# A change to a kernel

A Trainium2 kernel in Tile. Each change is traced through the code before it is run; then its result is given, and at the end why.

## The inputs

The reference program's inputs, by name, type and shape:

~~~text
x: float32 [2, 1024, 256]
cond_2048: float32 [2, 512]
cond_1024: float32 [2, 256]
mask_BxS_ik0: int32 [2, 1024]
mask_BxS_ff1: float32 [2, 1024]
L0_cond_ln_g: float32 [256]
L0_cond_ln_b: float32 [256]
L0_cond_ada_w: float32 [768, 512]
L0_cond_ada_b: float32 [768]
L0_cond_in_proj_w: float32 [1024, 256]
L0_cond_conv_w: float32 [512, 4]
L0_cond_conv_b: float32 [512]
L0_cond_x_proj_w: float32 [96, 512]
L0_cond_dt_proj_w: float32 [512, 64]
L0_cond_dt_proj_b: float32 [512]
L0_cond_A_log: float32 [512, 16]
L0_cond_D_param: float32 [512]
L0_cond_out_proj_w: float32 [256, 512]
L1_cond_norm1_g: float32 [256]
L1_cond_norm1_b: float32 [256]
L1_cond_norm2_g: float32 [256]
L1_cond_norm2_b: float32 [256]
L1_cond_Wx: float32 [512, 256]
L1_cond_bx: float32 [512]
L1_cond_Wz: float32 [512, 256]
L1_cond_bz: float32 [512]
L1_cond_Wf: float32 [256, 512]
L1_cond_bf: float32 [256]
L1_cond_Wada: float32 [768, 512]
L1_cond_bada: float32 [768]
L1_cond_Wc1: float32 [512, 512]
L1_cond_bc1: float32 [512]
L1_cond_Wc2: float32 [512, 512]
L1_cond_bc2: float32 [512]
L1_cond_Wdbc1: float32 [96, 512]
L1_cond_Wdt1: float32 [512, 64]
L1_cond_bdt1: float32 [512]
L1_cond_Alog1: float32 [512, 16]
L1_cond_Dp1: float32 [512]
L1_cond_Wdbc2: float32 [96, 512]
L1_cond_Wdt2: float32 [512, 64]
L1_cond_bdt2: float32 [512]
L1_cond_Alog2: float32 [512, 16]
L1_cond_Dp2: float32 [512]
L2_cond_norm_scale: float32 [256]
L2_cond_norm_bias: float32 [256]
L2_cond_Wq: float32 [256, 256]
L2_cond_bq: float32 [256]
L2_cond_Wk: float32 [256, 256]
L2_cond_bk: float32 [256]
L2_cond_Wv: float32 [256, 256]
L2_cond_bv: float32 [256]
L2_cond_film_emb_W: float32 [512, 512]
L2_cond_film_emb_b: float32 [512]
L2_cond_film_norm_scale: float32 [256]
L2_cond_film_norm_bias: float32 [256]
L2_cond_film_out_W: float32 [256, 256]
L2_cond_film_out_b: float32 [256]
L3_cond_norm_w: float32 [256]
L3_cond_norm_b: float32 [256]
L3_cond_q_w: float32 [256, 256]
L3_cond_q_b: float32 [256]
L3_cond_k_w: float32 [256, 256]
L3_cond_k_b: float32 [256]
L3_cond_v_w: float32 [256, 256]
L3_cond_v_b: float32 [256]
L3_cond_emb_w: float32 [512, 512]
L3_cond_emb_b: float32 [512]
L3_cond_sb_norm_w: float32 [256]
L3_cond_sb_norm_b: float32 [256]
L3_cond_out_w: float32 [256, 256]
L3_cond_out_b: float32 [256]
~~~

## The kernel

This version passes the check below. Parts that the changes do not touch are left out, as marked.

~~~python
from contextlib import ExitStack
import concourse.bass as bass
import concourse.tile as tile
from concourse import mybir
from concourse._compat import with_exitstack
from concourse.bass import ts
from concourse.bass_utils import run_bass_kernel_spmd
from concourse.masks import make_identity
F32 = mybir.dt.float32
I32 = mybir.dt.int32
AF = mybir.ActivationFunctionType
ALU = mybir.AluOpType
AX = mybir.AxisListType
B, T, D, DI, N, R = 2, 1024, 256, 512, 16, 64
H, DH = 16, 16
P = 128
NT = T // P
NS, DS = 4, 32
# ... lines 19 to 25 stand in the diff
    ("ln_g0", 2), ("ln_b0", 2), ("ada_b0", 4), ("conv_w", 16), ("conv_b", 4),
    ("dt_b0", 4), ("D0", 4), ("Alog0", 64),
    ("n2g", 2), ("n2b", 2), ("bx", 4), ("bz", 4), ("bc1", 4), ("bc2", 4),
    ("dt_b1", 4), ("dt_b2", 4), ("D1", 4), ("D2", 4), ("Alog1", 64), ("Alog2", 64),
    ("ng2", 2), ("nb2", 2), ("bk2", 2), ("emb_b2", 4), ("fg2", 2), ("fb2", 2),
    ("ng3", 2), ("nb3", 2), ("bq3", 4), ("bk3", 4), ("emb_b3", 4), ("fg3", 2), ("fb3", 2),
    ("mask3", 16),
):
    _COLS[_name] = (_NCOLS, _n)
    _NCOLS += _n
_ROWS = {n: i for i, n in enumerate(("bf1", "bq2", "bv2", "bo2", "bv3", "bo3"))}
@with_exitstack
def kernel_body(ctx: ExitStack, tc: tile.TileContext, a: dict, out: bass.AP):
# ... lines 39 to 58 stand in the diff
        return dram.tile(list(shape), F32, tag=name, name=name)
    work = [0]
    def mm(o, w, x, **kw):
        work[0] += x.shape[-1]
        nc.tensor.matmul(o, w, x, **kw)
    def flip(o, x):
        work[0] += P // 2
        nc.tensor.transpose(o, x, ident)
    cols = const.tile([P, _NCOLS], F32, tag="cols", name="cols")
    nc.sync.dma_start(cols, a["cols"])
    cT = const.tile([P, 4, B], F32, tag="cT", name="cT")
    nc.sync.dma_start(cT, a["condT"])
    mcol_i = const.tile([P, B * NT], I32, tag="mcol_i", name="mcol_i")
    nc.sync.dma_start(mcol_i, a["mask_i_cols"])
    ident = const.tile([P, P], F32, tag="ident", name="ident")
    make_identity(nc, ident)
# ... lines 75 to 80 left out
    blk = const.tile([P, P], F32, tag="blk", name="blk")
    nc.gpsimd.memset(blk, 1.0)
    blk3 = blk.rearrange("p (j i) -> p j i", i=DH)
    nc.gpsimd.affine_select(
        out=blk3, in_=blk3, compare_op=ALU.is_ge, fill=0.0, base=0,
        pattern=[[-DH, 8], [0, DH]], channel_multiplier=1,
    )
    nc.gpsimd.affine_select(
        out=blk3, in_=blk3, compare_op=ALU.is_ge, fill=0.0, base=DH - 1,
        pattern=[[DH, 8], [0, DH]], channel_multiplier=-1,
    )
    sel = const.tile([1, P], F32, tag="sel", name="sel")
# ... lines 93 to 98 left out
    def col(name, i=0, n=1):
        at, size = _COLS[name]
        assert i + n <= size
        return cols[:, at + i : at + i + n]
    def row(name):
        t = small.tile([1, D], F32, tag="row", name="row", bufs=1)
        nc.sync.dma_start(t, a["rows"][:, ts(_ROWS[name], D)])
        return t
# ... lines 107 to 112 left out
    sc = const.tile([P, 4, B], F32, tag="sc", name="sc")
    nc.scalar.activation(sc, cT, AF.Silu)
    def small_t(shape, tag, bufs=2):
        return small.tile(list(shape), F32, tag=tag, name=tag, bufs=bufs)
    def load_k(name, width):
        tiles = []
# ... lines 119 to 125 left out
        ps = bank()
# ... lines 127 to 139 left out
        ps = bank()
# ... lines 141 to 162 left out
    def cond_first():
        w = load_k("ada_w0", 2 * D)
        cond["aff0"] = affine(cond_cols(w, "ada_b0", 4), 2, 0, "ln_g0", "ln_b0", "aff0")
        def gates():
            scb = spread_cond()
            brow, w = abuf((1, D)), abuf((P, 4, D))
# ... lines 169 to 174 left out
            for b in range(B):
                cond["gate0"].append(
# ... lines 177 to 180 left out
    def cond_later():
        scb = spread_cond()
        brow = abuf((1, 3 * D))
        nc.sync.dma_start(brow, a["ada_row1"])
        w = load_k("ada_w1", 3 * D)
        g1 = abuf((P, 2, D))
        nc.sync.dma_start(g1[:, 0, :], a["norm1_g"].partition_broadcast(P))
        nc.sync.dma_start(g1[:, 1, :], a["norm1_b"].partition_broadcast(P))
        yield
        for b in range(B):
            o = cond_rows(w, scb, brow, 0, b, f"shift1_{b}")
            yield
# ... lines 193 to 199 stand in the diff
            nc.gpsimd.tensor_tensor(s, s, g1[:, 0, :], ALU.mult)
            cond["s1"].append(s)
            cond["o1"].append(o)
            yield
        for i in (2, 3):
            w = load_k(f"emb_w{i}", 2 * D)
            cond[f"aff{i}"] = affine(
# ... lines 207 to 215 stand in the diff
        nc.sync.dma_start(t, a[name])
        return t
    def positions(src, i):
        return src[ts(i, 512), :].rearrange("(t p) d -> p t d", p=P)
    def pipe(*pairs):
        last = None
# ... lines 222 to 227 stand in the diff
        yield
    def stats(src):
        mv = small_t((P, 4, 2), "mv", 4)
        for j in range(4):
            st = small_t((P, 6), "st", 4)
            nc.vector.bn_stats(st, src[:, j, :])
            nc.vector.bn_aggr(mv[:, j, :], st)
        return mv
    def root(mv):
        r = small_t((P, 4), "rstd", 4)
        nc.scalar.activation(r, mv[:, :, 1], AF.Ln, bias=eps)
        nc.scalar.activation(r, r, AF.Exp, scale=-0.5)
        return r
    def refine(mv, r):
        q = small_t((P, 4), "newt", 4)
        nc.vector.scalar_tensor_tensor(q, mv[:, :, 1], EPS, r, ALU.add, ALU.mult)
        nc.vector.tensor_tensor(q, q, r, ALU.mult)
        nc.vector.tensor_scalar(q, q, -0.5, 1.5, ALU.mult, ALU.add)
        nc.vector.tensor_tensor(r, r, q, ALU.mult)
        nc.vector.scalar_tensor_tensor(q, mv[:, :, 0], -1.0, r, ALU.mult, ALU.mult)
        return q
    def scaled(src, r, q):
        o = abuf((P, 4, D))
        for j in range(4):
            nc.scalar.activation(
                o[:, j, :], src[:, j, :], AF.Identity,
                bias=q[:, j : j + 1], scale=r[:, j : j + 1],
            )
        return o
    def normed(src, res):
        mvs = []
        for t in src:
            mvs.append(stats(t))
            yield
        rs = [root(mv) for mv in mvs]
        yield
        qs = [refine(mv, r) for mv, r in zip(mvs, rs)]
        yield
# ... lines 266 to 285 stand in the diff
        for k in range(n):
            mm(
                ps, w[:, k, wat + m * P : wat + (m + 1) * P], src[k][:, ts(ch, 512)],
# ... lines 289 to 297 stand in the diff
                res.append(abuf())
            kw = {} if bias is None else {"bias": bias(m)}
            nc.scalar.activation(res[-1][:, ts(ch, 512)], ps, AF.Identity, **kw)
        def leave(m):
            if func is AF.Silu:
                silu(res[-1])
            if to is not None:
                nc.sync.dma_start(to[ts(m, P), :], res[-1])
            if not keep:
                res.pop()
            if count is not None:
                count.append(m)
        ps = project(w, wat, src, 0, 0)
        yield
        for m in range(4):
            take(m, 0, ps)
            ps = project(w, wat, src, m, 1)
            yield
            take(m, 1, ps)
            if m < 3:
                ps = project(w, wat, src, m + 1, 0)
            if func is AF.Silu:
# ... lines 320 to 322 left out
    def by_position(w, src, t2, bias=None):
        ps = bank().rearrange("p (t d) -> p t d", t=2)
        n = len(src)
        for i in range(2):
            for k in range(n):
                mm(
                    ps[:, i, :], src[k][:, ts(2 * t2 + i, P)], w[:, k, :],
                    start=(k == 0), stop=(bias is None and k == n - 1),
                )
            if bias is not None:
                mm(ps[:, i, :], ones, bias, start=False, stop=True)
# ... lines 334 to 347 stand in the diff
        return t
    def ssm_inputs(key, u, w_xp, w_dt, dt_b, st):
        dbl = abuf((R + 2 * N, T))
        def low(ch):
            ps = bank()
            for k in range(4):
                mm(
                    ps[: R + 2 * N, :], w_xp[:, k, :], u[k][:, ts(ch, 512)],
# ... lines 356 to 358 left out
        def take(ch, ps):
            nc.scalar.copy(dbl[:, ts(ch, 512)], ps[: R + 2 * N, :])
        yield from pipe(*(
            (lambda ch=ch: low(ch), lambda ps, ch=ch: take(ch, ps)) for ch in range(2)
        ))
        st["bc"] = dbuf((2 * N, T), f"bc_{key}")
        nc.sync.dma_start(st["bc"], dbl[R : R + 2 * N, :])
        st["dt"] = dbuf((2, DI, T), f"dt_{key}")
        def high(d, ch):
            ps = bank()
            mm(ps, w_dt[:, ts(d, P)], dbl[:R, ts(ch, 512)], start=True, stop=True)
            return ps
        def parts(d, ch, ps, dt, dtu):
            nc.scalar.activation(dt[:, ts(ch, 512)], ps, AF.Abs, bias=col(dt_b, d))
            nc.scalar.activation(dtu[:, ts(ch, 512)], ps, AF.Relu, bias=col(dt_b, d))
        ps = high(0, 0)
        yield
        for d in range(4):
            dt, dtu = abuf(), abuf()
# ... lines 378 to 392 left out
    def layer0(b, st):
# ... lines 394 to 400 left out
        xn = [abuf() for _ in range(2)]
# ... lines 402 to 436 left out
    def layer1(b, x0, st1, st2):
        mz = []
        xn = []
# ... lines 440 to 448 left out
        def first():
            while not written[b]:
                yield 2 * T
            xt = [abuf((P, 4, D)) for _ in range(2)]
            for i in range(2):
                nc.sync.dma_start(xt[i], positions(x0, i))
            w_xz = weight("xz_w", 2, 2 * DI)
            st1["x"] = dbuf((T, D), f"x1{b}")
            yield 2 * T
            skip = []
            yield from normed(xt, skip)
            for v in skip:
                nc.vector.tensor_tensor(v, v, twice(cond["s1"][b], 4), ALU.mult)
                nc.gpsimd.tensor_tensor(v, v, twice(cond["o1"][b], 4), ALU.add)
                yield
            o = []
            yield from normed(skip, o)
            for i, v in enumerate(skip):
                nc.gpsimd.tensor_tensor(v, v, twice(cond["gate1"][b], 4), ALU.mult)
                nc.gpsimd.tensor_tensor(xt[i], xt[i], v, ALU.add)
                nc.sync.dma_start(positions(st1["x"], i), xt[i])
                yield
            xn.extend(abuf() for _ in range(2))
            yield from channels(
                o, xn, AF.Identity, lambda c: col("n2g", c), lambda c: col("n2b", c)
            )
            yield from projected(
                w_xz, DI, xn, AF.Identity, lambda m: col("bz", m), mz
            )
            st2["g"] = dbuf((DI, T), f"g1{b}")
            yield from projected(
                w_xz, 0, xn, AF.Silu, lambda m: col("bx", m), [], False, st2["g"], st2["gates"]
# ... lines 481 to 487 stand in the diff
            xr = small_t((P, 2, D), "xr")
            nc.sync.dma_start(xr, part(src, t2))
# ... lines 490 to 501 stand in the diff
    class Behind:
        def __init__(self):
            self.queue = []
            self.credit = 0
        def add(self, *steps):
            self.queue.extend(steps)
        def first(self, steps):
            self.queue.insert(0, steps)
        def step(self):
            while self.queue:
# ... lines 512 to 518 stand in the diff
        def slot(self, columns):
            self.credit = min(self.credit + columns, 2 * T)
            while self.queue and self.credit > 0:
                self.credit -= self.step()
        def until(self, done):
            while not done():
                assert self.queue
                self.step()
    behind = Behind()
    class Scan:
        def __init__(self, key, nA, Dp, rev, gate, add=None):
            self.st = {"key": key, "have": [], "gates": []}
            self.nA, self.Dp, self.rev, self.gate, self.add = nA, Dp, rev, gate, add
            self.bc = [[None] * NK, [None] * NK]
            self.sp, self.ys, self.rest, self.res = {}, {}, {}, []
        def load_bc(self, k):
            for w in range(2):
                t = bcp.tile([P, T], F32, tag="bc", name="bc")
                at = w * N + k * NS
                nc.sync.dma_start(
                    t,
                    self.st["bc"][at : at + NS, :].unsqueeze(0).to_broadcast([DS, NS, T]),
                )
                self.bc[w][k] = t
        def load_spread(self, c, w):
            behind.until(lambda: len(self.st["have"]) > c // 4)
            t = spread.tile([P, T], F32, tag=f"sp{w}", name=f"sp{w}")
            nc.sync.dma_start(
                t,
                self.st["dt"][w, c * DS : (c + 1) * DS, :]
                .unsqueeze(1).to_broadcast([DS, NS, T]),
            )
            self.sp[c, w] = t
        def load_rest(self, d):
            srcs = {"u": self.st["u"]}
            if self.add is not None:
                srcs["y"] = self.add.st["y"]
# ... lines 556 to 566 left out
        def decay(self, c, k):
            dA = wide("dA")
            at = c * NK + k
# ... lines 570 to 575 left out
        def tile(self, c, k, dA, e):
            far = k % 2 == 1 and c % 2 == 0
            h = e if far else dA
            if self.rev:
                nc.vector.tensor_tensor_scan(
                    h[:, ::-1], dA[:, ::-1], e[:, ::-1], 0.0, ALU.mult, ALU.add
                )
            else:
                nc.vector.tensor_tensor_scan(h, dA, e, 0.0, ALU.mult, ALU.add)
            eng = nc.gpsimd if far else nc.vector
            eng.tensor_tensor(e, h, self.bc[1][k], ALU.mult)
# ... lines 587 to 599 left out
        def fold(self, d, cp, k, es):
            for ch in range(2):
                for j, e in enumerate(es):
                    at = (2 * cp + j) * DS
# ... lines 604 to 607 left out
        def finish(self, d):
            t = yp.tile([P, T], F32, tag="y", name="y")
            if self.gate:
                nc.vector.tensor_tensor(t, self.ys[d], self.rest[d]["g"], ALU.mult)
                self.res.append(t)
            else:
                if d == 0:
                    self.st["y"] = dbuf((DI, T), f"y_{self.st['key']}")
                nc.scalar.copy(t, self.ys[d])
                nc.sync.dma_start(self.st["y"][ts(d, P), :], t)
    def chain(scans, rates, after):
# ... lines 619 to 622 left out
        made = {"decay": {}, "inputs": {}}
        def ahead(n, kind):
# ... lines 625 to 632 left out
        def following(p):
            q = p - pairs[p][3] + NK
            if q < len(pairs):
                i, d, cp, _ = pairs[q]
# ... lines 637 to 650 left out
        for p, (i, d, cp, k) in enumerate(pairs):
# ... lines 652 to 662 left out
            ahead(2 * p + 2, "inputs")
            if k == 2 and nxt:
                nxt[0].load_spread(nxt[1] + 1, 1)
            ahead(2 * p + 1, "decay")
            if p:
                fold(p - 1)
            first = cp == 0 and k == 0
            ended = first and p and ((i, d - 1) if d else (i - 1, 3))
            if ended and not scans[ended[0]].gate:
                scans[ended[0]].finish(ended[1])
            behind.slot(rates[i])
            s.tile(4 * d + 2 * cp, k, made["decay"].pop(2 * p), made["inputs"][2 * p])
            if ended:
                if scans[ended[0]].gate:
                    scans[ended[0]].finish(ended[1])
# ... lines 678 to 681 left out
            ahead(2 * p + 2, "decay")
            if k == 2 and nxt:
                nxt[0].load_spread(nxt[1] + 1, 0)
            ahead(2 * p + 3, "inputs")
            behind.slot(rates[i])
            s.tile(4 * d + 2 * cp + 1, k, made["decay"].pop(2 * p + 1), made["inputs"][2 * p + 1])
            if final and i + 1 < len(scans):
                scans[i + 1].load_bc(k)
# ... lines 690 to 798 stand in the diff
                rq[:, ts(t2, 2), :].rearrange("p t h -> p (t h)").unsqueeze(2)
# ... lines 800 to 908 stand in the diff
        s20 = Scan("20", negA[2], "D2", True, True, s10)
        s11 = Scan("11", negA[1], "D1", False, False)
        s21 = Scan("21", negA[2], "D2", True, True, s11)
        p00, p01 = layer0(0, s00.st), layer0(1, s01.st)
        p10, p20 = layer1(0, x0[0], s10.st, s20.st)
        p11, p21 = layer1(1, x0[1], s11.st, s21.st)
        later = cond_later()
        def out0(b, y):
            yield from residual(
                y, weight("out_w0", 4, D), None, cond["gate0"][b], a["x"][b], x0[b]
            )
            written[b] = True
        def out1(b, x1, y):
            yield from residual(
                y, weight("f_w", 4, D), row("bf1"), cond["gate1"][b], x1, x2[b]
            )
        behind.add(p00)
# ... lines 926 to 931 stand in the diff
            [
                lambda: behind.first(out0(0, s00.res)),
# ... lines 934 to 958 stand in the diff
    def cols(v):
        return v.reshape(-1, P).T
    def cols2(v):
        return v.reshape(-1, P, v.shape[1]).transpose(1, 0, 2).reshape(P, -1)
    def states(v):
        o = v.reshape(DI // DS, DS, NK, NS).transpose(1, 3, 0, 2)
        return o.reshape(P, -1)
    def heads(v, const_at=None):
        o = np.zeros((*v.shape[:-1], H, 32), v.dtype)
        o[..., :DH] = v.reshape(*v.shape[:-1], H, DH)
        if const_at is not None:
            o[..., const_at] = 1.0
        return o.reshape(*v.shape[:-1], H * 32)
    by_name = {
# ... lines 973 to 983 left out
        "ng2": cols(f["L2_cond_norm_scale"]), "nb2": cols(f["L2_cond_norm_bias"]),
        "bk2": cols(f["L2_cond_bk"]), "emb_b2": cols(f["L2_cond_film_emb_b"]),
        "fg2": cols(f["L2_cond_film_norm_scale"]), "fb2": cols(f["L2_cond_film_norm_bias"]),
        "ng3": cols(f["L3_cond_norm_w"]), "nb3": cols(f["L3_cond_norm_b"]),
        "bq3": cols(heads(f["L3_cond_q_b"], 17)), "bk3": cols(heads(f["L3_cond_k_b"], 16)),
# ... lines 989 to 1035 left out
~~~

## The check

Each version is built for the chip and then run in the instruction-level simulator with its race detector on. The run must end, and the outputs must be finite and agree with the reference within bounds. A version can fail by a data race, a semaphore race, a deadlock, NaN or inf, wrong values, a read of memory that it has not written, or a refusal by the build. The simulator fills memory that was never written with NaN and refuses most reads of bytes that still belong to an earlier tile. Tile gives a tile its slot at its first write; tiles of one tag take their slots in the order in which the code first writes them, while other ready work may be reordered; a deadlock over slots is found when the kernel is built.

## Change 1, to the kernel above

~~~diff
--- before.py
+++ after.py
@@ -19,7 +19,8 @@
 NK = N // NS
 EPS = 1e-5
 NEG = -1e30
-RATES = (1350, 1250, 700, 950, 760, 800)
+RATES = (1350, 1250, 700, 950, 800, 1400)
+RATES3 = (520, 400)
 _COLS = {}
 _NCOLS = 0
 for _name, _n in (
@@ -39,20 +40,22 @@
     nc = tc.nc
     const = ctx.enter_context(tc.tile_pool(name="const", bufs=1))
     wp = ctx.enter_context(tc.tile_pool(name="wp", bufs=1))
-    act = ctx.enter_context(tc.tile_pool(name="act", bufs=13))
+    act = ctx.enter_context(tc.tile_pool(name="act", bufs=14))
     hbp = ctx.enter_context(tc.tile_pool(name="hbp", bufs=6))
     small = ctx.enter_context(tc.tile_pool(name="small", bufs=2))
     dram = ctx.enter_context(tc.tile_pool(name="dram", bufs=1, space=bass.MemoryType.DRAM))
-    psC = ctx.enter_context(tc.tile_pool(name="psC", bufs=2, space=bass.MemoryType.PSUM))
     home = [act]
-    def abuf(shape=(P, T), dtype=F32):
-        return home[0].tile(list(shape), dtype, tag="act", name="act_t")
-    wides = []
-    def wide(tag="wide"):
-        bufs = {"dA": 2, "ys": 1, "wide": 3}[tag]
-        return wides[-1].tile([P, T], F32, tag=tag, name=f"{tag}_t", bufs=bufs)
-    def bank():
-        return psC.tile([P, 512], F32, tag="bank", name="bank_t")
+    def abuf(shape=(P, T), dtype=F32, pool=None):
+        return (pool or home[0]).tile(list(shape), dtype, tag="act", name="act_t")
+    psum = []
+    def wide(tag):
+        bufs = {"dA": 2, "ys": 1}[tag]
+        return psum[-1].tile([P, T], F32, tag=tag, name=f"{tag}_t", bufs=bufs)
+    def bank(tag=None):
+        tag = tag or mode["bank"]
+        return psum[-1].tile([P, 512], F32, tag=tag, name=f"{tag}_t", bufs=banks[tag])
+    banks = {"bank": 2, "av": 1, "sc": 6}
+    mode = {"bank": "bank", "part": False, "least": 640}
     def hb():
         return hbp.tile([P, T], F32, tag="hb", name="hb_t")
     def dbuf(shape, name):
@@ -193,7 +196,7 @@
             s = cond_rows(w, scb, brow, D, b, f"scale1_{b}")
             yield
             cond["gate1"].append(cond_rows(w, scb, brow, 2 * D, b, f"gate1_{b}"))
-            t = small_t((P, D), "t")
+            t = small_t((P, 2, D), "t2", 1)[:, 0, :]
             nc.gpsimd.tensor_scalar(s, s, 1.0, None, ALU.add)
             nc.gpsimd.tensor_tensor(t, s, g1[:, 1, :], ALU.mult)
             nc.gpsimd.tensor_tensor(o, o, t, ALU.add)
@@ -207,9 +210,11 @@
                 cond_cols(w, f"emb_b{i}", 4), 0, 2, f"fg{i}", f"fb{i}", f"aff{i}"
             )
             yield
-    def weight(name, k, width):
+    def weight(name, k, width, at=0):
         t = wp.tile([P, k, width], F32, tag=f"w{k * width}", name=f"w_{name}")
-        nc.sync.dma_start(t, a[name].rearrange("(k p) m -> p k m", p=P))
+        nc.sync.dma_start(
+            t, a[name].rearrange("(k p) m -> p k m", p=P)[:, :, at : at + width]
+        )
         return t
     def weight64(name):
         t = wp.tile([R, DI], F32, tag="dt", name=f"w_{name}")
@@ -222,6 +227,8 @@
         for make, use in pairs:
             if last is not None:
                 last[0](last[1])
+                if mode["part"]:
+                    yield
             last = (use, make())
             yield
         last[0](last[1])
@@ -266,20 +273,28 @@
         for t, r, q in zip(src, rs, qs):
             res.append(scaled(t, r, q))
             yield
-    def channels(src, dst, func, scale, bias):
+    def silu(t):
+        nc.scalar.activation(t, t, AF.Silu)
+        nc.scalar.preload_act_table_set("natural_log_exp_and_others")
+    def channels(src, dst, func, scale, bias, halves=(0, 1)):
         def turn(i, c):
             ps = bank()
             for j in range(4):
-                flip(ps[:, ts(j, P)], src[i][:, j, ts(c, P)])
+                flip(ps[:, ts(j, P)], src[halves.index(i)][:, j, ts(c, P)])
             return ps
         def take(i, c, ps):
             nc.scalar.activation(
-                dst[c][:, ts(i, 512)], ps, func, bias=bias(c), scale=scale(c)
-            )
-        return pipe(*(
+                dst[c][:, ts(i, 512)], ps, AF.Identity, bias=bias(c), scale=scale(c)
+            )
+        yield from pipe(*(
             (lambda i=i, c=c: turn(i, c), lambda ps, i=i, c=c: take(i, c, ps))
-            for i in range(2) for c in range(2)
+            for i in halves for c in range(2)
         ))
+        if func is AF.Silu:
+            done = slice(512 * halves[0], 512 * halves[-1] + 512)
+            nc.scalar.activation(dst[0][:, done], dst[0][:, done], func)
+            silu(dst[1][:, done])
+            yield
     def project(w, wat, src, m, ch):
         ps = bank()
         n = len(src)
@@ -289,9 +304,6 @@
                 start=(k == 0), stop=(k == n - 1),
             )
         return ps
-    def silu(t):
-        nc.scalar.activation(t, t, AF.Silu)
-        nc.scalar.preload_act_table_set("natural_log_exp_and_others")
     def projected(w, wat, src, func, bias, res, keep=True, to=None, count=None):
         def take(m, ch, ps):
             if ch == 0:
@@ -334,14 +346,6 @@
         return ps
     def twice(v, n=2):
         return v.unsqueeze(1).to_broadcast([P, n, D])
-    def heads4(w, src):
-        pair = [wide() for _ in range(2)]
-        for j in range(4):
-            r = slice(32 * j, 32 * j + 32)
-            nc.tensor.matmul(
-                pair[j // 2][:, ts(j % 2, 512)], w(r), src(r), start=True, stop=True
-            )
-        return pair
     def diag(v, name):
         t = small_t((P, P), name, 1 if name != "dgD" else 2)
         nc.gpsimd.tensor_scalar(t, ident, v, None, ALU.mult)
@@ -481,7 +485,7 @@
             )
             yield from one_way(1, st1)
         return first(), one_way(2, st2)
-    def residual(y, w, bias, gate, src, dst):
+    def residual(y, w, bias, gate, src, dst, t2s=range(NT // 2)):
         def part(v, t2):
             return v[ts(t2, 2 * P), :].rearrange("(t p) d -> p t d", p=P)
         def make(t2):
@@ -490,12 +494,15 @@
             return xr, by_position(w, y, t2, bias)
         def use(t2, v):
             xr, ps = v
-            t = small_t((P, 2, D), "t2")
-            nc.vector.tensor_tensor(t, ps, twice(gate), ALU.mult)
-            nc.gpsimd.tensor_tensor(xr, xr, t, ALU.add)
+            if gate is None:
+                nc.vector.tensor_tensor(xr, xr, ps, ALU.add)
+            else:
+                t = small_t((P, 2, D), "t2", 1)
+                nc.vector.tensor_tensor(t, ps, twice(gate), ALU.mult)
+                nc.gpsimd.tensor_tensor(xr, xr, t, ALU.add)
             nc.sync.dma_start(part(dst, t2), xr)
         return pipe(*(
-            (lambda t2=t2: make(t2), lambda v, t2=t2: use(t2, v)) for t2 in range(NT // 2)
+            (lambda t2=t2: make(t2), lambda v, t2=t2: use(t2, v)) for t2 in t2s
         ))
     x0 = [dbuf((T, D), f"x0{b}") for b in range(B)]
     written = [False] * B
@@ -512,7 +519,7 @@
                 at = work[0]
                 try:
                     least = next(self.queue[0])
-                    return max(work[0] - at, least or 640)
+                    return max(work[0] - at, least or mode["least"])
                 except StopIteration:
                     self.queue.pop(0)
             return 0
@@ -690,109 +697,133 @@
         fold(len(pairs) - 1)
         scans[-1].finish(3)
         after[-1]()
-    def run(steps):
-        for _ in steps:
-            pass
-    def stylize(b, xb, y, aff, w_o, bias, last):
+    def stylize(b, y, aff, w_o, bias, src, dst, halves=(0, 1)):
         s, o = cond[aff]
+        yn = []
+        yield from normed(y, yn)
+        y.clear()
         hT = [abuf() for _ in range(2)]
-        yn = []
-        run(normed(y, yn))
-        run(channels(
-            yn, hT, AF.Silu, lambda c: s[:, c, b : b + 1], lambda c: o[:, c, b : b + 1]
-        ))
-        for t2 in range(NT // 2):
-            ps = by_position(w_o, hT, t2, bias)
-            xs = xb[t2 // 2][:, ts(t2 % 2, 2), :]
-            nc.vector.tensor_tensor(xs, xs, ps, ALU.add)
-            if last:
-                nc.sync.dma_start(
-                    out[b, ts(t2, 2 * P), :].rearrange("(t p) d -> p t d", p=P), xs
-                )
-    def normed_channels(xb, g, bias):
-        xn = [abuf() for _ in range(2)]
+        yield from channels(
+            yn, hT, AF.Silu, lambda c: s[:, c, b : b + 1], lambda c: o[:, c, b : b + 1], halves
+        )
+        yield from residual(
+            hT, w_o, bias, None, src, dst, range(2 * halves[0], 2 * halves[-1] + 2)
+        )
+    def normed_channels(src, g, bias, xn):
+        xb = [abuf((P, 4, D)) for _ in range(2)]
+        for i in range(2):
+            nc.sync.dma_start(xb[i], positions(src, i))
+        yield 2 * T
         o = []
-        run(normed(xb, o))
-        run(channels(o, xn, AF.Identity, lambda c: col(g, c), lambda c: col(bias, c)))
-        return xn
-    def layer2(b, xb, w2):
-        xn = normed_channels(xb, "ng2", "nb2")
-        mneg_i = abuf((P, T), I32)
+        yield from normed(xb, o)
+        xn.extend(abuf() for _ in range(2))
+        yield from channels(o, xn, AF.Identity, lambda c: col(g, c), lambda c: col(bias, c))
+    def layer2(b, src, dst):
+        w2 = weight("w2", 2, 4 * D)
+        xn = []
+        yield from normed_channels(src, "ng2", "nb2", xn)
+        mneg_i, mneg = abuf((P, T), I32), abuf()
         nc.sync.dma_start(mneg_i, a["mask_i"][b].partition_broadcast(P))
-        mneg = abuf()
+        yield 2 * T
         nc.vector.tensor_scalar(mneg, mneg_i, 1.0, NEG, ALU.is_equal, ALU.mult)
         kp = [abuf((P, 4, D)) for _ in range(2)]
         for c in range(2):
             kT = abuf()
-            for ch in range(2):
+            def masked(ch, ps):
                 nc.vector.scalar_tensor_tensor(
-                    kT[:, ts(ch, 512)], project(w2, D, xn, c, ch), col("bk2", c),
-                    mneg[:, ts(ch, 512)], ALU.add, ALU.add,
-                )
-            mx = small.tile([P, 1], F32, tag="kmx", name="kmx")
+                    kT[:, ts(ch, 512)], ps, col("bk2", c), mneg[:, ts(ch, 512)],
+                    ALU.add, ALU.add,
+                )
+            yield from pipe(*(
+                (lambda ch=ch: project(w2, D, xn, c, ch), lambda ps, ch=ch: masked(ch, ps))
+                for ch in range(2)
+            ))
+            mx = small_t((P, 1), "kmx")
             nc.vector.tensor_reduce(mx, kT, AX.X, ALU.max, negate=True)
-            sm = small.tile([P, 1], F32, tag="ksm", name="ksm")
+            yield
+            sm = small_t((P, 1), "ksm")
             nc.scalar.activation(kT, kT, AF.Exp, bias=mx, accum_out=sm)
+            yield
             nc.vector.reciprocal(sm, sm)
             nc.vector.tensor_scalar(kT, kT, sm, None, ALU.mult)
-            for i in range(2):
+            yield
+            def turned(i):
                 ps = bank()
                 for j in range(4):
-                    nc.tensor.transpose(ps[:, ts(j, P)], kT[:, ts(4 * i + j, P)], ident)
-                nc.scalar.copy(
-                    kp[i][:, :, ts(c, P)], ps.rearrange("p (t d) -> p t d", t=4)
-                )
+                    flip(ps[:, ts(j, P)], kT[:, ts(4 * i + j, P)])
+                return ps
+            def put(i, ps):
+                nc.scalar.copy(kp[i][:, :, ts(c, P)], ps.rearrange("p (t d) -> p t d", t=4))
+            yield from pipe(*(
+                (lambda i=i: turned(i), lambda ps, i=i: put(i, ps)) for i in range(2)
+            ))
         r_bv2 = row("bv2")
         vp = [abuf((P, 4, D)) for _ in range(2)]
-        for t2 in range(NT // 2):
-            ps = by_position(w2[:, :, 2 * D : 3 * D], xn, t2, r_bv2)
+        def kept(t2, ps):
             for i in range(2):
                 t = 2 * t2 + i
                 nc.vector.tensor_scalar(
                     vp[t // 4][:, t % 4, :], ps[:, i, :],
                     keep[:, b * NT + t : b * NT + t + 1], None, ALU.mult,
                 )
+        yield from pipe(*(
+            (lambda t2=t2: by_position(w2[:, :, 2 * D : 3 * D], xn, t2, r_bv2),
+             lambda ps, t2=t2: kept(t2, ps))
+            for t2 in range(NT // 2)
+        ))
         r_bq2 = row("bq2")
         qT = [abuf() for _ in range(2)]
-        rq = small.tile([P, NT, H], F32, tag="rq", name="rq")
+        rq = small.tile([P, NT, H], F32, tag="rq", name="rq", bufs=1)
         for t2 in range(NT // 2):
             ps = by_position(w2[:, :, 0:D], xn, t2, r_bq2)
+            yield
             pv = ps.rearrange("p t (h e) -> p (t h) e", e=DH)
-            mx = small.tile([P, 2 * H], F32, tag="qmx", name="qmx")
+            mx = small_t((P, 2 * H), "qmx")
             nc.vector.tensor_reduce(mx, pv, AX.X, ALU.max)
-            q = small.tile([P, 2, D], F32, tag="t2", name="t2")
+            q = small_t((P, 2, D), "t2", 1)
             qv = q.rearrange("p t (h e) -> p (t h) e", e=DH)
             nc.vector.tensor_tensor(
                 qv, pv, mx.unsqueeze(2).to_broadcast([P, 2 * H, DH]), ALU.subtract
             )
+            yield
             nc.scalar.activation(q, q, AF.Exp)
+            yield
+            ps = bank()
+            for c in range(2):
+                for i in range(2):
+                    flip(ps[:, ts(2 * c + i, P)], q[:, i, ts(c, P)])
             rv = rq[:, ts(t2, 2), :].rearrange("p t h -> p (t h)")
             nc.vector.tensor_reduce(rv, qv, AX.X, ALU.add)
             nc.vector.reciprocal(rv, rv)
-            ps = bank()
-            for c in range(2):
-                for i in range(2):
-                    nc.tensor.transpose(ps[:, ts(2 * c + i, P)], q[:, i, ts(c, P)], ident)
+            yield
             for c in range(2):
                 nc.scalar.copy(qT[c][:, ts(t2, 256)], ps[:, ts(c, 256)])
-        at = small.tile([P, 2, P], F32, tag="at", name="at")
-        for c in range(2):
+            yield
+        at = small.tile([P, 2, P], F32, tag="at", name="at", bufs=1)
+        def inner(c):
             ps = bank()
             for t in range(NT):
-                nc.tensor.matmul(
+                mm(
                     ps[:, :P], vp[t // 4][:, t % 4, ts(c, P)], kp[t // 4][:, t % 4, ts(c, P)],
                     start=(t == 0), stop=(t == NT - 1),
                 )
-            nc.vector.tensor_tensor(at[:, c, :], ps[:, :P], blk, ALU.mult)
+            return ps
+        yield from pipe(*(
+            (lambda c=c: inner(c),
+             lambda ps, c=c: nc.vector.tensor_tensor(at[:, c, :], ps[:, :P], blk, ALU.mult))
+            for c in range(2)
+        ))
         y = [abuf((P, 4, D)) for _ in range(2)]
-        for t2 in range(NT // 2):
+        def outer(t2):
             ps = bank()
             for i in range(2):
                 for c in range(2):
-                    nc.tensor.matmul(
+                    mm(
                         ps[:, ts(2 * i + c, P)], qT[c][:, ts(2 * t2 + i, P)], at[:, c, :],
                         start=True, stop=True,
                     )
+            return ps
+        def divided(t2, ps):
             nc.vector.tensor_tensor(
                 y[t2 // 2][:, ts(t2 % 2, 2), :].rearrange("p t (h e) -> p (t h) e", e=DH),
                 ps.rearrange("p (h e) -> p h e", e=DH),
@@ -800,109 +831,194 @@
                 .to_broadcast([P, 2 * H, DH]),
                 ALU.mult,
             )
-        stylize(b, xb, y, "aff2", w2[:, :, 3 * D :], row("bo2"), False)
-    def layer3(b, xb, w_qk, w_vo):
-        xn = normed_channels(xb, "ng3", "nb3")
+        yield from pipe(*(
+            (lambda t2=t2: outer(t2), lambda ps, t2=t2: divided(t2, ps))
+            for t2 in range(NT // 2)
+        ))
+        yield from stylize(b, y, "aff2", w2[:, :, 3 * D :], row("bo2"), src, dst)
+    def layer3(b, src, st):
+        xn = []
+        w_qk, w_v = weight("qk_w3", 2, 2 * DI), weight("vo_w3", 2, D)
+        yield from normed_channels(src, "ng3", "nb3", xn)
         mrow = abuf((1, T))
         nc.sync.dma_start(mrow, a["mask_f"][b : b + 1, :])
-        nc.vector.tensor_scalar(mrow, mrow, 1.0, 1e6, ALU.subtract, ALU.mult)
         r_bv3 = row("bv3")
-        va = []
-        for t2 in range(NT // 2):
+        def masked(t2, ps):
             v = abuf((P, 2, H, 32))
             nc.gpsimd.memset(v, 0.0)
             nc.gpsimd.memset(v[:, :, :, DH : DH + 1], 1.0)
-            ps = by_position(w_vo[:, :, 0:D], xn, t2, r_bv3)
             for i in range(2):
                 nc.vector.tensor_scalar(
                     v[:, i, :, 0:DH], ps[:, i, :].rearrange("p (h e) -> p h e", e=DH),
                     col("mask3", b * NT + 2 * t2 + i), None, ALU.mult,
                 )
-            va.append(v)
-        ya = []
+            st["v"].append(v)
+        yield from pipe(*(
+            (lambda t2=t2: by_position(w_v, xn, t2, r_bv3),
+             lambda ps, t2=t2: masked(t2, ps))
+            for t2 in range(NT // 2)
+        ))
+        nc.vector.tensor_scalar(mrow, mrow, 1.0, 1e6, ALU.subtract, ALU.mult)
+        def keys(g, ch):
+            ps = bank()
+            for k in range(2):
+                mm(
+                    ps, w_qk[:, k, 512 + g * P : 512 + (g + 1) * P], xn[k][:, ts(ch, 512)],
+                    start=(k == 0), stop=False,
+                )
+            mm(ps, sel, mrow[:, ts(ch, 512)], start=False, stop=True)
+            return ps
         for g in range(4):
-            qa, ka = abuf(), abuf()
-            for ch in range(2):
-                nc.scalar.activation(
-                    qa[:, ts(ch, 512)], project(w_qk, 0, xn, g, ch), AF.Identity,
-                    bias=col("bq3", g),
-                )
-                ps = bank()
-                for k in range(2):
-                    nc.tensor.matmul(
-                        ps, w_qk[:, k, 512 + g * P : 512 + (g + 1) * P], xn[k][:, ts(ch, 512)],
-                        start=(k == 0), stop=False,
-                    )
-                nc.tensor.matmul(ps, sel, mrow[:, ts(ch, 512)], start=False, stop=True)
-                nc.scalar.activation(
-                    ka[:, ts(ch, 512)], ps, AF.Identity, bias=col("bk3", g)
-                )
-            mx = abuf((P, NT, P))
-            nc.gpsimd.memset(mx, 0.0)
-            mh = small.tile([P, NT, 2, 4], F32, tag="mh", name="mh")
-            for t in range(NT):
-                for ch in range(2):
-                    pair = heads4(lambda r: qa[r, ts(t, P)], lambda r: ka[r, ts(ch, 512)])
-                    for i in range(2):
-                        nc.vector.tensor_reduce(
-                            mh[:, t, ch, ts(i, 2)],
-                            pair[i].rearrange("p (j k) -> p j k", j=2), AX.X, ALU.max,
-                        )
-            nc.vector.tensor_tensor(
-                mx.rearrange("p t (j i) -> p t j i", i=32)[:, :, :, DH],
-                mh[:, :, 0, :], mh[:, :, 1, :], ALU.max,
-            )
-            for ch in range(2):
-                ps = bank()
-                for t in range(4):
-                    nc.tensor.transpose(ps[:, ts(t, P)], mx[:, 4 * ch + t, :], ident)
-                nc.vector.tensor_tensor(
-                    qa[:, ts(ch, 512)], qa[:, ts(ch, 512)], ps, ALU.subtract
-                )
-            def scores(step):
-                ch, t = divmod(step, NT)
-                return heads4(lambda r: ka[r, ts(t, P)], lambda r: qa[r, ts(ch, 512)])
-            yg = abuf()
-            ahead = scores(0)
-            for step in range(2 * NT):
-                ch, t = divmod(step, NT)
-                if t == 0:
-                    av = bank()
-                es = [hb() for _ in range(2)]
-                for e, ps in zip(es, ahead):
-                    nc.scalar.activation(e, ps, AF.Exp)
-                if step + 1 < 2 * NT:
-                    ahead = scores(step + 1)
-                for j in range(4):
-                    nc.tensor.matmul(
-                        av[32 * j : 32 * j + 32, :],
-                        va[t // 2][:, t % 2, 4 * g + j, :], es[j // 2][:, ts(j % 2, 512)],
-                        start=(t == 0), stop=(t == NT - 1),
-                    )
-                if t == NT - 1:
-                    nc.vector.tensor_copy(yg[:, ts(ch, 512)], av)
-            ya.append(yg)
-        y = [abuf((P, 4, D)) for _ in range(2)]
-        for t in range(NT):
+            qa, ka = [abuf(pool=act if b else None) for _ in range(2)]
+            def put(o, ch, bias, ps):
+                nc.scalar.activation(o[:, ts(ch, 512)], ps, AF.Identity, bias=bias)
+            yield from pipe(
+                *((lambda ch=ch: project(w_qk, 0, xn, g, ch),
+                   lambda ps, ch=ch: put(qa, ch, col("bq3", g), ps)) for ch in range(2)),
+                *((lambda ch=ch: keys(g, ch),
+                   lambda ps, ch=ch: put(ka, ch, col("bk3", g), ps)) for ch in range(2)),
+            )
+            st["qk"].append((qa, ka))
+            yield
+    def last(b, st, src, i):
+        w_o = weight("vo_w3", 2, D, D)
+        y = [abuf((P, 4, D))]
+        def turn(t):
             ps = bank()
             for g in range(4):
-                nc.tensor.transpose(ps[:, ts(g, P)], ya[g][:, ts(t, P)], ident)
+                flip(ps[:, ts(g, P)], st["y"][g][:, ts(t, P)])
+            return ps
+        def divide(t, ps):
             pv = ps.rearrange("p (h e) -> p h e", e=32)
-            rs = small.tile([P, H, 1], F32, tag="rs", name="rs")
+            rs = small_t((P, H, 1), "rs")
             nc.vector.reciprocal(rs, pv[:, :, DH : DH + 1])
             nc.vector.tensor_tensor(
-                y[t // 4][:, t % 4, :].rearrange("p (h e) -> p h e", e=DH),
+                y[0][:, t % 4, :].rearrange("p (h e) -> p h e", e=DH),
                 pv[:, :, 0:DH], rs.to_broadcast([P, H, DH]), ALU.mult,
             )
-        stylize(b, xb, y, "aff3", w_vo[:, :, D:], row("bo3"), True)
+        yield from pipe(*(
+            (lambda t=t: turn(t), lambda ps, t=t: divide(t, ps))
+            for t in range(4 * i, 4 * i + 4)
+        ))
+        yield from stylize(b, y, "aff3", w_o, row("bo3"), src, out[b], (i,))
+    def attention(sts, done):
+        groups = [(b, g) for b in range(B) for g in range(4)]
+        mx, mh = {}, {}
+        def qk(n):
+            b, g = groups[n]
+            behind.until(lambda: len(sts[b]["qk"]) > g)
+            return sts[b]["qk"][g]
+        def score(n, step, j, top):
+            qa, ka = qk(n)
+            r = slice(32 * j, 32 * j + 32)
+            at, wide_at = divmod(step, 2) if top else divmod(step, NT)[::-1]
+            w, x = (qa, ka) if top else (ka, qa)
+            ps = bank("sc")
+            nc.tensor.matmul(
+                ps, w[r, ts(at, P)], x[r, ts(wide_at, 512)], start=True, stop=True
+            )
+            return ps
+        def top(n, step, j, ps):
+            t, ch = divmod(step, 2)
+            if n not in mh:
+                mh[n] = small.tile([P, NT, 2, 4], F32, tag="mh", name="mh", bufs=2)
+            nc.vector.tensor_reduce(mh[n][:, t, ch, j : j + 1], ps, AX.X, ALU.max)
+        def maxima(n, half):
+            h = slice(4 * half, 4 * half + 4)
+            nc.vector.tensor_tensor(
+                tops.rearrange("p t (j i) -> p t j i", i=32)[:, :, :, DH],
+                mh[n][:, h, 0, :], mh[n][:, h, 1, :], ALU.max,
+            )
+            yield
+            ps = bank("sc")
+            for t in range(4):
+                flip(ps[:, ts(t, P)], tops[:, t, :])
+            yield
+            qa = qk(n)[0]
+            nc.vector.tensor_tensor(
+                qa[:, ts(half, 512)], qa[:, ts(half, 512)], ps, ALU.subtract
+            )
+            yield
+        tops = abuf((P, 4, P))
+        nc.gpsimd.memset(tops, 0.0)
+        def sums(n, step, es):
+            b, g = groups[n]
+            ch, t = divmod(step, NT)
+            if t == 0:
+                sums.av = bank("av")
+            for j in range(4):
+                nc.tensor.matmul(
+                    sums.av[32 * j : 32 * j + 32, :],
+                    sts[b]["v"][t // 2][:, t % 2, 4 * g + j, :], es[j // 2][:, ts(j % 2, 512)],
+                    start=(t == 0), stop=(t == NT - 1),
+                )
+            if t == NT - 1:
+                if ch == 0:
+                    sts[b]["y"].append(abuf())
+                nc.vector.tensor_copy(sts[b]["y"][-1][:, ts(ch, 512)], sums.av)
+        late = None
+        half1 = None
+        for n in range(-1, len(groups)):
+            has_e, has_m = n >= 0, n + 1 < len(groups)
+            rate = RATES3[max(n, 0) // 4]
+            half0 = None
+            for step in range(2 * NT):
+                if half1 is not None:
+                    next(half1)
+                if step == 9 and has_m:
+                    half0 = maxima(n + 1, 0)
+                if half0 is not None and step < 12:
+                    next(half0)
+                es = [hb() for _ in range(2)] if has_e else None
+                for part in range(2):
+                    e = [2 * part, 2 * part + 1]
+                    m = [2 - 2 * part, 3 - 2 * part]
+                    if not has_m:
+                        e, m = (range(4), []) if part == 0 else ([], [])
+                    if not has_e:
+                        e, m = ([], range(4)) if part == 0 else ([], [])
+                    made = []
+                    for i in range(4):
+                        for js, kind in ((e, False), (m, True)):
+                            if i < len(js):
+                                ps = score(n + 1 if kind else n, step, js[i], kind)
+                                made.append((kind, js[i], ps))
+                    for kind, j, ps in made:
+                        if kind:
+                            top(n + 1, step, j, ps)
+                        else:
+                            nc.scalar.activation(
+                                es[j // 2][:, ts(j % 2, 512)], ps, AF.Exp
+                            )
+                    if part == 0 and late is not None:
+                        sums(*late)
+                        if late[0] % 4 == 3 and late[1] == NT - 1:
+                            done(late[0] // 4, 0)
+                        late = None
+                    behind.slot(rate)
+                if has_e:
+                    late = (n, step, es)
+                if step == 2:
+                    half1 = None
+            if has_m:
+                half1 = maxima(n + 1, 1)
+            if n in (3, 7):
+                sums(*late)
+                late = None
+                done(n // 4, 1)
+        mode.update(bank="sc", part=False)
+        while behind.queue:
+            behind.step()
     x2 = [dbuf((T, D), f"x2{b}") for b in range(B)]
+    x3 = [dbuf((T, D), f"x3{b}") for b in range(B)]
+    ctx.enter_context(tc.manual_schedule())
+    sts = [{"v": [], "qk": [], "y": []} for _ in range(B)]
     with ExitStack() as s:
-        s.enter_context(tc.manual_schedule())
         bcp, spread, fin, yp = [
             s.enter_context(tc.tile_pool(name=n, bufs=k))
             for n, k in (("bcp", 8), ("spread", 3), ("fin", 1), ("yp", 4))
         ]
-        wides.append(s.enter_context(tc.tile_pool(name="psS", bufs=1, space=bass.MemoryType.PSUM)))
+        psum.append(s.enter_context(tc.tile_pool(name="psS", bufs=1, space=bass.MemoryType.PSUM)))
         s00 = Scan("00", negA[0], "D0", False, True)
         s01 = Scan("01", negA[0], "D0", False, True)
         s10 = Scan("10", negA[1], "D1", False, False)
@@ -926,6 +1042,7 @@
         for _ in range(7):
             behind.step()
         behind.add(cond_first(), p01, later, p10, p20, p11, p21)
+        front = [layer2(0, x2[0], x3[0]), layer3(0, x3[0], sts[0])]
         chain(
             [s00, s01, s10, s20, s11, s21],
             RATES,
@@ -934,25 +1051,21 @@
                 lambda: behind.first(out0(1, s01.res)),
                 lambda: None,
                 lambda: behind.first(out1(0, s10.st["x"], s20.res)),
+                lambda: behind.add(*front),
                 lambda: None,
-                lambda: behind.first(out1(1, s11.st["x"], s21.res)),
             ],
         )
-        while behind.queue:
-            behind.step()
+        behind.until(lambda: len(sts[0]["qk"]) == 3)
+        for _ in out1(1, s11.st["x"], s21.res):
+            pass
     home[0] = ctx.enter_context(tc.tile_pool(name="act2", bufs=20))
-    wides.append(ctx.enter_context(tc.tile_pool(name="psA", bufs=3, space=bass.MemoryType.PSUM)))
-    w2 = weight("w2", 2, 4 * D)
-    xb = []
-    for b in range(B):
-        xb.append([abuf((P, 4, D)) for _ in range(2)])
-        for i in range(2):
-            nc.sync.dma_start(xb[b][i], positions(x2[b], i))
-        layer2(b, xb[b], w2)
-    w_qk = weight("qk_w3", 2, 2 * DI)
-    w_vo = weight("vo_w3", 2, 2 * D)
-    for b in range(B):
-        layer3(b, xb[b], w_qk, w_vo)
+    psum.append(ctx.enter_context(tc.tile_pool(name="psA", bufs=1, space=bass.MemoryType.PSUM)))
+    banks["bank"] = 1
+    mode.update(part=True, least=320)
+    def done(b, half):
+        behind.add(last(b, sts[b], x3[b], half))
+    behind.add(layer2(1, x2[1], x3[1]), layer3(1, x3[1], sts[1]))
+    attention(sts, done)
 def _layout(i):
     import numpy as np
     f = {k: np.asarray(v) for k, v in i.items()}
~~~

### Trace

1. Hunks in order.
 - `RATES` and `RATES3` alter budgets.
 - `act` goes 13 to 14; `psC` is gone, and `bank()` draws on `psum[-1]` with tags bank/av/sc.
 - `cond_later` borrows tag `t2` at one buffer.
 - `weight` gains `at`.
 - `pipe` may yield between use and make.
 - `channels` becomes a generator with `halves`, and Silu is applied afterwards.
 - `heads4` is removed.
 - `residual` gains `gate=None` and `t2s`.
 - `Behind.step` uses `mode["least"]`.
 - `stylize`, `normed_channels`, `layer2` and `layer3` become generators; `last` and `attention` are new.
 - `manual_schedule` is entered on `ctx`; layers 2 and 3 of batch 0 run behind the last scan.

2. PSUM space. In `psS`: dA is 2 x 4 KiB per partition (4 banks), ys 2 banks, bank 2. That is 8. In `psA`, `banks["bank"] = 1`, so bank 1, av 1, sc 6: again 8. The wide tags are not used in `psA`. Both fit the eight banks.

3. Does a suspended step hold a `psS` bank when that pool closes? `behind.until(lambda: len(sts[0]["qk"]) == 3)` stops at the bare `yield` after `st["qk"].append`. The preceding `pipe` has used its last tile by then. `out1(1, ...)` is run to its end before the `with` closes. No bank is pending.

4. The test is `== 3`; can the chain pass it? During s21 there are 4 x 2 x 4 = 32 pairs, two slots each: 64 x 1400 = 89600 columns, plus at most 2048 credit. Layer 2 costs: normalisation and turn about 9100, mask 2048, keys 2 x 6528, values 6784, queries 4 x 4096, inner and outer about 5900, stylize about 14500. That is near 67700. Layer 3 adds about 9100 and 6800, then 6400 per group, reaching three groups near 102800 and a fourth near 109200. The chain stops before the third, so `until` ends at exactly three. The left-out chain lines hide the exact call point of `after[4]`, but the margin is over 10000 columns.

5. Slots of `act` in layer 3 of batch 0: xn 2, mrow 1, v 4, three qa/ka pairs 6, so 13 of 14. A fourth pair would make 15, with none releasable. That pair is built after `home[0]` becomes `act2`, and `abuf` reads `home[0]` at the call. Layer 2 peaks lower: xn 2, kp 2, vp 2, qT 2 and then y 2 is at most 10.

6. Slots of `act` for batch 1: `pool=act if b else None` puts 8 tiles there, beside v of batch 0 (4, held through n = 3) and pairs 0 to 2. If all eight came while pair 2 was live the count is 4 + 2 + 8 = 14. For 16 they would have to come during n = 1. The slots give 32 x 520 = 16640 per group, so about 50000 by the end of n = 1, while layer 2 alone, at least 320 a step, is already above or near that. The eight cannot all arrive so early. xn and mrow of batch 0 are freed once pair 3 is made, and that generator precedes `layer2(1...)` in the queue.

7. Slots of `act2`, 20: tops 1, pair 3 is 2, batch 0's outputs 4, layer 2 at most 10: 17. Later: tops 1, outputs 4 + 4, xn 2, mrow 1, v 4 is 16; xn and mrow are already free when `last` adds y 1, yn 1, hT 2. It fits.

8. Single bank in `psA`: `pipe` calls `last[0](last[1])` before `make()`, so one tile is live at a time. The query loop consumes `pv` before its second `bank()`, and copies out before the next trip. `score` calls `qk(n)` ahead of `bank("sc")`, and the work run there uses tag bank, so partly filled `made` lists cannot starve it.

9. Run of `attention`. n = -1: part 0 makes four tops, part 1 none. n = 0: part 0 makes e 0,1 and m 2,3; part 1 the rest; four sc of six. n = 7: e is `range(4)` in part 0. `es[j // 2]` is filled before `sums(*late)` one step later; hb needs 4 of 6.

10. Is qa overwritten while its old value is needed? Top steps 0 to 7 cover t 0 to 3, reading qa's first half. `maxima(n + 1, 0)` runs at steps 9, 10, 11. Steps 8 to 15 read the second half, changed at steps 0 to 2 of the next n. Exp scores read the second half from step 8, because `divmod(step, NT)[::-1]` gives (t, ch). The `tops` halves are used at steps 0 to 2 and 9 to 11, never together. `mh` has two buffers: the old one is read until step 0 while the new is filled. Values hold.

11. Bank conflicts between row tiles: the Trainium skill's PSUM page says different row tiles may not write one bank at once. Each score j takes its own `bank("sc")` tile, hence its own bank; reuse waits on the ACT or DVE reader. `av` outputs lie in four different quadrants with full-K operands, so each group's start flag clears only its quadrant.

12. Is `last(b, 0)` early? It is added after `sums` of step 7 of the fourth group, when all four `st["y"]` have their first 512 columns. It turns t 0 to 3 only; `halves=(i,)` makes `src[halves.index(i)]` index 0; Silu covers only `done`; residual reads `range(0, 2)`. For i = 1, columns 512 to 1023 and `range(2, 4)`. No unwritten half is read.

13. Shared single buffers. `row`: bv2 is finished before bq2, bq2 before bo2; `out1(1)` loads bf1 after layer 3's value pipe ended. `t2`: layer 2 holds q over yields, but `out1(0)` was queued ahead of `front`, and `out1(1)` follows layer 2. Tag w2048: w2, then qk_w3, then w2, in queue order. w512: `vo_w3` columns 0:D, then D:2D in `last`, after layer 3.

14. Operands: `residual` with `gate=None` has xr in SBUF and ps in PSUM on VectorE, one PSUM input. GpSimd touches SBUF only. DRAM x2 and x3 are written before their readers are traced.

15. SBUF growth: act 4 KiB, w512 perhaps 2 KiB; t, t2, at and rq give back about 5.5 KiB. The total cannot be formed.

16. Forecast: no fault is found. The riskiest access is the fourth qa/ka pair of batch 0, closed by the `== 3` stop and the `home[0]` change before it. Remaining doubt is in left-out lines and in slot timing. The version should pass.

Verdict before the run: it passes the check (chance of passing: 73 in 100).

### Result

The version passed the check.

## Why change 1 passed

A near version deadlocked:

~~~text
DeadlockException: Deadlock detected!
Tile w_w2_6950 (needed by I-6951, InstDMACopy from kernel.py::215) is waiting for a slot of tag 'w2048' of pool 'wp' (bufs=1); all of that tag's slots are held by w_qk_w3_6438.
Tile act_t_6845 (needed by I-6920, InstActivation from kernel.py::877) is waiting for a slot of tag 'act' of pool 'act' (bufs=14); all of that tag's slots are held by act_t_6549, act_t_6550, act_t_6591, act_t_6612, act_t_6630, act_t_6652, act_t_6672, act_t_6688, act_t_6689, act_t_6732, act_t_6733, act_t_6752, act_t_6753, act_t_6844.
[cut]
~~~

From that version to this one:

~~~diff
--- before.py
+++ after.py
@@ -46,6 +46,6 @@
     dram = ctx.enter_context(tc.tile_pool(name="dram", bufs=1, space=bass.MemoryType.DRAM))
     home = [act]
-    def abuf(shape=(P, T), dtype=F32):
-        return home[0].tile(list(shape), dtype, tag="act", name="act_t")
+    def abuf(shape=(P, T), dtype=F32, pool=None):
+        return (pool or home[0]).tile(list(shape), dtype, tag="act", name="act_t")
     psum = []
     def wide(tag):
@@ -528,7 +528,4 @@
             while self.queue and self.credit > 0:
                 self.credit -= self.step()
-        def finish(self, steps):
-            while any(steps is q for q in self.queue):
-                self.step()
         def until(self, done):
             while not done():
@@ -873,5 +870,5 @@
             return ps
         for g in range(4):
-            qa, ka = abuf(), abuf()
+            qa, ka = [abuf(pool=act if b else None) for _ in range(2)]
             def put(o, ch, bias, ps):
                 nc.scalar.activation(o[:, ts(ch, 512)], ps, AF.Identity, bias=bias)
@@ -1060,7 +1057,6 @@
         )
         behind.until(lambda: len(sts[0]["qk"]) == 3)
-        steps = out1(1, s11.st["x"], s21.res)
-        behind.first(steps)
-        behind.finish(steps)
+        for _ in out1(1, s11.st["x"], s21.res):
+            pass
     home[0] = ctx.enter_context(tc.tile_pool(name="act2", bufs=20))
     psum.append(ctx.enter_context(tc.tile_pool(name="psA", bufs=1, space=bass.MemoryType.PSUM)))
~~~

Where it could most easily have broken is the hand-over from pool `act` to `act2`. `behind.until(lambda: len(sts[0]["qk"]) == 3)` stops `layer3(0, ...)` at the yield after its third append, with 13 of 14 `act` slots in use: xn 2, mrow 1, v 4, three pairs 6. The fourth qa/ka pair must take its pool after `home[0]` becomes `act2`.

`for _ in out1(1, s11.st["x"], s21.res): pass` keeps that true, because it drives `out1` without touching the queue.

In the near version `behind.first(steps)` and `behind.finish(steps)` drove it through `Behind.step`. On `StopIteration`, that method pops the finished generator and, still inside `while self.queue`, calls `next` on the following one. Finishing `out1` therefore pushed `layer3` one step further while `home[0]` was still `act`, and pair four was requested there. The message lists 14 holders, `act_t_6844` the last, and `act_t_6845` waiting: that pair's qa and ka. By the diff's line numbers `kernel.py::877` is the activation in `put`, and in the near version only batch 0's `layer3` reaches it with `home[0]` still `act`. The stalled projection keeps `w_qk_w3_6438` in the only `w2048` slot, so `w_w2_6950` waits too.

The deciding rule, slots given at first write and deadlock found while building, comes from the check and the message.

On a chip. No chip run of this version is shown, and a pass in the simulator leaves that open.

The trace in hindsight. The forecast was right. Step 5 decided it: it counted 13 of 14 slots and saw that a fourth pair in `act` makes 15, exactly the near version's deadlock. Steps 5 and 16 credit the `== 3` stop and the `home[0]` change. They leave out that `Behind.step` runs on into the next generator, so the direct loop over `out1` is what preserves that stop. Step 4 rested partly on left-out chain lines, and step 15 left the SBUF total open; the pass settles both doubts for this build.

To carry over. When one generator of a work queue must finish before a pool is switched, check whether the stepping function continues into the next generator on `StopIteration`, and which pool that extra step would request tiles from.
